# A change to a kernel

A Trainium2 kernel in raw Bass for eight cores. Each change is traced through the code before it is run; then its result is given, and at the end why.

## The inputs

The reference program's inputs, by name, type and shape, before any split over the cores:

~~~text
x: float32 [4, 512, 512]
ctx_1024: float32 [4, 512, 256]
L0_xattn_in_proj_w: float32 [512, 256]
L0_xattn_conv_w: float32 [512, 4]
L0_xattn_conv_b: float32 [512]
L0_xattn_x_proj_w: float32 [48, 512]
L0_xattn_dt_proj_w: float32 [512, 16]
L0_xattn_dt_proj_b: float32 [512]
L0_xattn_A_log: float32 [512, 16]
L0_xattn_D: float32 [512]
L0_ffn_lut: float32 [16]
L0_ffn_gate_idx: int32 [1376, 512]
L0_ffn_up_idx: int32 [1376, 512]
L0_ffn_down_idx: int32 [512, 1376]
~~~

## The kernel

This version passes the check below. Parts that the changes do not touch are left out, as marked.

~~~python
from contextlib import ExitStack
import concourse.bass as bass
import concourse.mybir as mybir
ALU = mybir.AluOpType
ACT = mybir.ActivationFunctionType
AX = mybir.AxisListType
F32 = mybir.dt.float32
F16 = mybir.dt.float16
I32 = mybir.dt.int32
I16 = mybir.dt.int16
P = 128
EPS = 1e-5
INTER = 1376
CORES = 8
def mamba_ffn(nc, ctx_t, x_gate, x_own, win_t, conv_w, conv_b, xproj_t, dt_t, dt_b, a_log, d_skip, lut_rep, shape_c,
              idx_gu, idx_dn, out):
    DM, L = ctx_t.shape
    DI = win_t.shape[1]
    DS = a_log.shape[1]
    DR = dt_t.shape[0]
    KC = conv_w.shape[1]
    NX = xproj_t.shape[1]
    TO, HID = x_own.shape
    ET, KM, TT, ST = DI // P, DM // P, TO // P, HID // P
    OWN = L - TO
    NLUT = 16
    NPAIR = NLUT // 2
    HALF = P // 2
    KG = HID // HALF
    JT = -(-INTER // P)
    NH = 2 * JT
    JD = 5
    NS = NH + JD
    TREE = JT - JD
    GRP = 2
    NGRP = DS // GRP
    DEC_RING = 3
    FAR, EVEN = 2, 6
    HSLOTS = 4
    YSLOTS = 3
    RING = 4
    ACT_LINES = (5, 3, 1, 6, 2, 4, 0)
    LINES = len(ACT_LINES)
    PLANES = NLUT // 2
    def rows(j):
        return min(P, INTER - j * P)
    def width(s):
        return KG * rows(s // 2) if s < NH else 2 * HID
    def gu_col(s):
        return sum(width(t) for t in range(s))
    def units(s):
        return [(c, min(512, width(s) - c)) for c in range(0, width(s), 512)]
    def unit_no(s):
        return sum(len(units(t)) for t in range(s))
    b_d = nc.dram_tensor("b_scratch", [DS, L], F32, kind="Internal").ap()
    ctx = ExitStack()
    with ctx:
        def sem(name):
            return ctx.enter_context(nc.semaphore(name))
        def sb(name, shape, dt=F32, stack=ctx):
            return stack.enter_context(nc.sbuf_tensor(name, shape, dt))
        bank = [ctx.enter_context(nc.psum_tensor(f"bank{i}", [P, 512], F32)) for i in range(8)]
# ... lines 63 to 66 left out
        x1 = sb("x1", [P, TT, HID])
        gz = sb("gz", [P, TT, DI])
        acc_d = sb("acc_d", [P, TT, DI])
        z_t = sb("z_t", [P, TT, DI])
        ct = sb("ct", [P, TT, DS])
# ... lines 72 to 77 left out
        ident, stripe = consts[:, 0:P], consts[:, P:2 * P]
# ... lines 79 to 81 left out
        lut_half, lut_all = lut_s[:, 0:NLUT // 2], lut_s[:, NLUT // 2:]
        lut_d = sb("lut_d", [P, NPAIR])
# ... lines 84 to 87 left out
        sc = sb("sc", [P, 8])
        out_scale, tanh_scale = sc[:, 0:1], sc[:, 1:2]
        half = sb("half", [P, ST])
        neg_ident = sb("neg_ident", [P, P], F16)
        stats = sb("stats", [P, ST, 6])
        mv = sb("mv", [P, ST, 2])
        zsc = sb("zsc", [P, 4, ST])
        stats2 = sb("stats2", [P, TT, 6])
        mv2 = sb("mv2", [P, TT, 2])
        nsc = sb("nsc", [P, 4, TT])
        zn = x1[:].rearrange("p a (b t) -> p (a b) t", t=TO)
        z_tanh = z_t[:].rearrange("p a (b t) -> p (a b) t", t=TO)
        with ExitStack() as before:
# ... lines 101 to 121 left out
        wd_hi, wd_lo = wd[:, :, 0, :], wd[:, :, 1, :]
        pair = sb("pair", [P, 2, NPAIR, HID])
        bit0 = sb("bit0", [P, 2, HID], I16)
        bits = sb("bits", [P, 3, HID], I16)
# ... lines 126 to 130 left out
        xn = sb("xn", [P, TT, KG, 2, HALF])
        xt_hi = sb("xt_hi", [P, KG, TO], F16)
        xt_lo = sb("xt_lo", [P, KG, TO], F16)
        g_tanh = sb("g_tanh", [P, RING, TO])
        q_gate = sb("q_gate", [P, RING, TO])
        h_hi = sb("h_hi", [P, JT, TO], F16)
        sb("under_planes", [P, PLANES * KG * P - TT * HID * 2 - KG * TO - 2 * RING * TO - JT * TO // 2])
        out_sb = sb("out_sb", [P, TT, HID])
        h_lo = sb("h_lo", [P, JT, TO], F16)
        names = """warm_ready cw_loaded cb_loaded vec_loaded consts_loaded lut_loaded xg_loaded proj_loaded
# ... lines 141 to 143 left out
            lnt_ready delta_ready du_ready ctt_ready ct_ready ud_ready ud_copied zstat zpow zn_ready ztanh_ready
            gz_ready gzt_ready gz_copied b_stored idx_cast planes_ready unit_ready unit_copied db_done dec_done scan_done
            ht_ready yp_ready y_even y_odd merged accd_done x1_ready fin_stat npow xn_ready xnt_ready xhi_ready
            xsub_ready xlo_ready negi_ready
            bit0_ready masks_ready pairs_act line_seven picked level wdhi_ready wdlo_ready gu_ready tanh_ready q_ready
            hs_ready hhi_ready hlo_ready dn_ready out_ready out_stored""".split()
        S = {name: sem(name) for name in names}
        idx_loaded = [sem(f"idx_loaded{i}") for i in range(2)]
        in_loaded = [sem(f"in_loaded{k}") for k in range(KM)]
# ... lines 153 to 155 left out
        DEC_BANK = (0, 1, 2)
        CONV_BANK = (7, 3, 4, 5)
        CONV_PE = 2
        XP_ORDER = (2, 0, 3, 1)
        U_ORDER = (2, 3, 0, 1)
        V_COUNT = {2: 1, 3: 2, 0: 4, 1: 6}
        WARM = 9
        GU_BANK = (7, 0, 1, 2)
        OUT_BANK = (3, 4)
        TURN_BANK = (3, 4)
        DECAY_BANK = (5, 6, 7)
        IN_SCAN = 2
        SCAN_STEPS = [min(NS, IN_SCAN + (n * (NS - IN_SCAN)) // (DS - 1)) for n in range(DS + 1)]
        assert SCAN_STEPS[DS] == NS
        GATES = ((), (0,), (1, 2), (3, 4), (5, 6), (7, 8), (9,), (10,))
        assert TREE == 6 and [j for g in GATES for j in g] == list(range(JT))
        def idx_count(s):
            return sum(16 if t < NH else 32 for t in range(s % 2, s + 1, 2))
        def decay_bank(n, et):
            return bank[DECAY_BANK[(n * ET + et) % DEC_RING]]
        @block.sync
        def _(sp):
            def load_idx(s):
                if s >= 2:
                    sp.wait_ge(S["idx_cast"], s - 1)
                if s < NH:
                    w = width(s)
                    sp.dma_start(idx_in[:, s % 2, 0:w], idx_gu[:, gu_col(s):gu_col(s) + w])\
                        .then_inc(idx_loaded[s % 2], 16)
                else:
                    j = s - NH
                    for side in range(2):
                        sp.dma_start(idx_in[side * HALF:(side + 1) * HALF, s % 2, :].rearrange("p (a h) -> p a h", a=2),
                                     idx_dn[:, j * HID:(j + 1) * HID].rearrange("(a p) h -> p a h", a=2))\
                            .then_inc(idx_loaded[s % 2], 16)
            for k in range(KM):
                sp.dma_start(ctx_sb[:, k, :], ctx_t[k * P:(k + 1) * P, :]).then_inc(in_loaded[k], 16)
                sp.dma_start(win_sb[:, k, :], win_t[k * P:(k + 1) * P, :]).then_inc(in_loaded[k], 16)
            sp.dma_start(xproj_sb[:], xproj_t.rearrange("(t p) k -> p t k", p=P)).then_inc(S["proj_loaded"], 16)
            sp.dma_start(dt_sb[:], dt_t).then_inc(S["proj_loaded"], 16)
            sp.wait_ge(in_loaded[KM - 1], 32)
            sp.dma_start(xg_sb[:], x_gate.rearrange("(s p) h -> p s h", p=P)).then_inc(S["xg_loaded"], 16)
            load_idx(0)
            load_idx(1)
            load_idx(2)
            sp.wait_ge(S["xdbl_copied"], 1)
            sp.dma_start(b_d, xdbl[DR:DR + DS, :]).then_inc(S["b_stored"], 16)
            sp.wait_ge(S["b_stored"], 16)
            sp.wait_ge(S["xp_ready"], ET)
            for g in range(NGRP):
                if g >= 2:
                    for s in range(SCAN_STEPS[(g - 2) * GRP], SCAN_STEPS[(g - 1) * GRP]):
                        if s + 2 < NS:
                            load_idx(s + 2)
                    sp.wait_ge(S["db_done"], (g - 1) * GRP)
                sp.dma_start(b_rows[:, g % 2], b_d[g * GRP:(g + 1) * GRP, :].partition_broadcast(P))\
                    .then_inc(b_loaded[g % 2], 16)
                if g == 1:
                    load_idx(3)
            for s in range(SCAN_STEPS[DS - 2 * GRP], NS - 2):
                load_idx(s + 2)
            sp.wait_ge(S["idx_cast"], NS)
            sp.dma_start(out_sb[:], x_own.rearrange("(c p) h -> p c h", p=P)).then_inc(S["x_loaded"], 16)
            for tt in range(TT):
                sp.wait_ge(S["out_ready"], tt + 1)
                sp.dma_start(out[tt * P:(tt + 1) * P, :], out_sb[:, tt, :]).then_inc(S["out_stored"], 16)
            sp.wait_ge(S["out_stored"], TT * 16)
        @block.gpsimd
        def _(pool):
            pool.memset(half[:], -0.5).then_inc(S["half_ready"], 1)
            for et in range(ET):
                pool.memset(xpad[:, et, 0:KC - 1], 0.0).then_inc(S["pad_zero"], 1)
# ... lines 228 to 232 left out
            pool.tensor_scalar(xproj_sb[:], xproj_sb[:], 0.5, 1.0, ALU.mult, ALU.mult).then_inc(S["proj_half"], 1)
            pool.wait_ge(S["vec_loaded"], 48)
            pool.tensor_scalar(d_half, vec[:, 2, :], 0.5, 1.0, ALU.mult, ALU.mult).then_inc(S["halves_ready"], 1)
            pool.tensor_scalar(neg_ident[:], ident, -1.0, 1.0, ALU.mult, ALU.mult).then_inc(S["negi_ready"], 1)
            pool.wait_ge(S["zstat"], ST + 3)
            pool.wait_ge(S["half_ready"], 1)
            pool.tensor_tensor(zsc[:, 2, :], zsc[:, 0, :], half[:], ALU.pow).then_inc(S["zpow"], 1)
            pool.wait_ge(S["zpow"], 1)
            pool.tensor_scalar(zsc[:, 3, :], zsc[:, 2, :], 0.5, 1.0, ALU.mult, ALU.mult).then_inc(S["zpow"], 1)
            pool.wait_ge(S["zpow"], 2)
            for st in range(ST):
                pool.tensor_scalar(zn[:, st, :], xg_sb[:, st, 0:TO], zsc[:, 1, st:st + 1], zsc[:, 3, st:st + 1],
                                   ALU.add, ALU.mult).then_inc(S["zn_ready"], 1)
            pool.dma_start(idx_d[:], idx_dn[:, JD * HID:].rearrange("p (j h) -> p j h", j=TREE)).then_inc(S["idxd_loaded"], 16)
            def state(n):
# ... lines 248 to 259 left out
            def add(n):
                pool.wait_ge(S["yp_ready"], (n + 1) * TT)
                if n == 0:
                    pool.wait_ge(S["ud_copied"], TT)
                if n % 2 == 0:
                    if n >= 2:
                        pool.wait_ge(S["y_even"], 16 * (n // 2))
                    pool.dma_start(acc_d[:], y_part[:, n % YSLOTS], accum_op=ALU.add).then_inc(S["y_even"], 16)
                else:
                    if n >= 5:
                        pool.wait_ge(S["y_odd"], 16 * ((n - 3) // 2))
                    pool.dma_start(z_t[:], y_part[:, n % YSLOTS], accum_op=ALU.add).then_inc(S["y_odd"], 16)
            def merge():
                pool.wait_ge(S["yp_ready"], (DS - 1) * TT)
                pool.wait_ge(S["planes_ready"], PLANES * NS)
                pool.wait_ge(S["y_odd"], 16 * (DS // 2 - 2))
                pool.tensor_tensor(z_t[:], z_t[:], y_part[:, (DS - 2) % YSLOTS], ALU.add).then_inc(S["merged"], 1)
                pool.wait_ge(S["merged"], 1)
                pool.wait_ge(S["y_even"], 16 * (DS // 2 - 1))
                pool.tensor_tensor(acc_d[:], acc_d[:], z_t[:], ALU.add).then_inc(S["merged"], 1)
            for n in range(1, DS):
                if n == DS - 1:
                    add(n - 2)
                state(n)
                if 2 <= n < DS - 1 and n != 3:
                    add(n - 2)
            merge()
            pool.wait_ge(S["fin_stat"], 4)
            pool.tensor_tensor(nsc[:, 2, :], nsc[:, 0, :], half[:, 0:TT], ALU.pow).then_inc(S["npow"], 1)
            pool.wait_ge(S["npow"], 1)
            pool.tensor_scalar(nsc[:, 3, :], nsc[:, 2, :], 256.0, 1.0, ALU.mult, ALU.mult).then_inc(S["npow"], 1)
        @block.scalar
        def _(act):
            act.dma_start(cw[:], conv_w.rearrange("(t p) k -> p t k", p=P)).then_inc(S["cw_loaded"], 16)
# ... lines 294 to 302 left out
            def copy_units(s):
                for i, (c, w) in enumerate(units(s)):
                    k = unit_no(s) + i
                    act.wait_ge(S["unit_ready"], k + 1)
                    if s < NH:
                        act.copy(w_gu[:, gu_col(s) + c:gu_col(s) + c + w], bank[DEC_BANK[k % 3]][:, 0:w])\
                            .then_inc(S["unit_copied"], 1)
                    else:
                        r = slice(i * HALF, (i + 1) * HALF)
                        act.copy(wd_hi[r, s - NH, :], bank[DEC_BANK[k % 3]][0:HALF, :])
                        act.copy(wd_lo[r, s - NH, :], bank[DEC_BANK[k % 3]][HALF:P, :]).then_inc(S["unit_copied"], 1)
            def cast(s):
                act.wait_ge(idx_loaded[s % 2], idx_count(s))
                if s >= 2:
                    act.wait_ge(S["planes_ready"], (s - 1) * PLANES)
                w = width(s)
                act.activation(idx_s[:, s % 2, 0:w], idx_in[:, s % 2, 0:w], ACT.Identity, bias=below)\
                    .then_inc(S["idx_cast"], 1)
            def decay(r):
                n, et = r // ET, r % ET
                if r >= DEC_RING:
                    act.wait_ge(S["scan_done"], r - DEC_RING + 1)
                if n == 0:
                    act.wait_ge(S["delta_ready"], et + 1)
                act.activation(decay_bank(n, et)[:], delta[:, et, :], ACT.Exp,
                               scale=neg_a[:, et, n:n + 1]).then_inc(S["dec_done"], 1)
# ... lines 329 to 397 left out
            for n in range(DS):
# ... lines 399 to 403 left out
                if n == 1:
                    for tt in range(TT):
                        act.wait_ge(S["gzt_ready"], tt + 1)
                        act.copy(gz[:, tt, :], bank[TURN_BANK[tt]][:]).then_inc(S["gz_copied"], 1)
                if n:
                    for s in range(SCAN_STEPS[n - 1], SCAN_STEPS[n]):
                        copy_units(s)
                        if s + 2 < NS:
                            cast(s + 2)
                if n + 1 < DS:
                    for r in range((n + 1) * ET, (n + 1) * ET + DEC_RING):
                        decay(r)
                    weigh(n)
            def lines(j):
                act.wait_ge(S["bit0_ready"], j + 1)
                if j < 2:
                    act.wait_ge(S["ht_ready"], (DS - 2 + 2 * j) * TT)
                for k in ACT_LINES:
                    if j >= 2 and k == 6:
                        act.wait_ge(S["picked"], 2 * (j - 1))
                    if j >= 2 and k == 4:
                        act.wait_ge(S["level"], j - 1)
                    if j >= 2 and k == 0:
                        act.wait_ge(S["wdlo_ready"], j - 1)
                    act.activation(pair[:, j % 2, k, :], bit0[:, j % 2, :], ACT.Identity, scale=lut_d[:, k:k + 1],
                                   bias=lut_all[:, 2 * k:2 * k + 1]).then_inc(S["pairs_act"], 1)
            def high_down(j):
                act.wait_ge(S["level"], j + 1)
                if j == 0:
                    act.wait_ge(S["scan_done"], DS * ET)
                    act.wait_ge(S["merged"], 2)
                act.copy(wd_hi[:, JD + j, :], pair[:, j % 2, 0, :]).then_inc(S["wdhi_ready"], 1)
            def gate(j):
                r = rows(j)
                act.wait_ge(S["gu_ready"], j + 1)
                if j >= RING:
                    act.wait_ge(S["q_ready"], j - RING + 1)
                act.activation(g_tanh[0:r, j % RING, :], bank[GU_BANK[j % 4]][0:r, 0:TO], ACT.Tanh,
                               scale=tanh_scale[0:r, :]).then_inc(S["tanh_ready"], 1)
            def high_h(j):
                r = rows(j)
                act.wait_ge(S["hs_ready"], j + 1)
                act.copy(h_hi[0:r, j, :], q_gate[0:r, j % RING, :]).then_inc(S["hhi_ready"], 1)
            lines(0)
            lines(1)
            for g in range(KG // 2):
                act.wait_ge(S["xnt_ready"], g + 1)
                act.copy(xt_hi[:, 2 * g:2 * g + 2, :], bank[3 + g][:].rearrange("p (a t) -> p a t", t=TO))\
                    .then_inc(S["xhi_ready"], 1)
            for g in range(KG // 2):
                act.wait_ge(S["xsub_ready"], g + 1)
                act.copy(xt_lo[:, 2 * g:2 * g + 2, :], bank[3 + g][:].rearrange("p (a t) -> p a t", t=TO))\
                    .then_inc(S["xlo_ready"], 1)
            for j in range(TREE):
                for i in GATES[j]:
                    gate(i)
                high_down(j)
                if j:
                    for i in GATES[j - 1]:
                        high_h(i)
                if j + 2 < TREE:
                    lines(j + 2)
            for j in range(TREE, TREE + 2):
                for i in GATES[j]:
                    gate(i)
                for i in GATES[j - 1]:
                    high_h(i)
            high_h(JT - 1)
        @block.vector
        def _(dve):
            dve.memset(warm[:], 0.0).then_inc(S["warm_ready"], 1)
# ... lines 475 to 516 left out
            def take(i):
                et = U_ORDER[i]
                dve.wait_ge(S["vh_ready"], V_COUNT[et])
                dve.scalar_tensor_tensor(u_sb[:, et, :], v_tanh[:, et, :], 1.0, delta[:, et, :],
                                         ALU.add, ALU.mult).then_inc(S["u_ready"], 1)
# ... lines 522 to 587 left out
            def scans(n):
                dve.wait_ge(S["db_done"], n + 1)
                for et in range(ET):
                    dve.wait_ge(S["dec_done"], n * ET + et + 1)
                    dve.tensor_tensor_scan(h[:, n % HSLOTS, et, :], decay_bank(n, et)[:],
                                           h[:, n % HSLOTS, et, :], 0.0, ALU.mult, ALU.add).then_inc(S["scan_done"], 1)
            def last_output(n):
                dve.wait_ge(S["merged"], 2)
                dve.wait_ge(S["ct_ready"], 1)
                for tt in range(TT):
                    dve.wait_ge(S["ht_ready"], n * TT + tt + 1)
                    dve.scalar_tensor_tensor(acc_d[:, tt, :], bank[TURN_BANK[tt]][:], ct[:, tt, n:n + 1],
                                             acc_d[:, tt, :], ALU.mult, ALU.add).then_inc(S["accd_done"], 1)
            for n in range(DS):
                scans(n)
                if n == 0:
                    dve.wait_ge(S["ztanh_ready"], 1)
                    dve.scalar_tensor_tensor(zn, z_tanh, 1.0, zn, ALU.add, ALU.mult).then_inc(S["gz_ready"], 1)
                for s in range(SCAN_STEPS[n], SCAN_STEPS[n + 1]):
                    planes(s)
            def lowest_bit(j):
                if j == 0:
                    dve.wait_ge(S["idxd_loaded"], 16)
                    dve.wait_ge(S["db_done"], DS)
                if j >= 2:
                    dve.wait_ge(S["pairs_act"], (j - 1) * LINES)
                dve.tensor_scalar(bit0[:, j % 2, :], idx_d[:, j, :], 1, None, ALU.bitwise_and)\
                    .then_inc(S["bit0_ready"], 1)
            def line_seven(j):
                dve.wait_ge(S["bit0_ready"], j + 1)
                if j < 2:
                    dve.wait_ge(S["ht_ready"], (DS - 2 + 2 * j) * TT)
                else:
                    dve.wait_ge(S["picked"], 2 * (j - 2) + 1)
                dve.tensor_scalar(pair[:, j % 2, NPAIR - 1, :], bit0[:, j % 2, :], lut_d[:, NPAIR - 1:NPAIR],
                                  lut_all[:, NLUT - 2:NLUT - 1], ALU.mult, ALU.add).then_inc(S["line_seven"], 1)
            def low_down(j):
                dve.wait_ge(S["wdhi_ready"], j + 1)
                dve.tensor_tensor(wd_lo[:, JD + j, :], pair[:, j % 2, 0, :], wd_hi[:, JD + j, :], ALU.subtract)\
                    .then_inc(S["wdlo_ready"], 1)
            def mask(j, i):
                if j >= 1:
                    if i < 2:
                        dve.wait_ge(S["picked"], 2 * (j - 1) + i + 1)
                    else:
                        dve.wait_ge(S["level"], j)
                dve.tensor_scalar(bits[:, i, :], idx_d[:, j, :], 2 << i, None, ALU.bitwise_and)\
                    .then_inc(S["masks_ready"], 1)
            def select(j):
                dve.wait_ge(S["pairs_act"], (j + 1) * LINES)
                dve.wait_ge(S["line_seven"], j + 1)
                for i, inc in ((0, S["picked"]), (1, S["picked"]), (2, S["level"])):
                    k = NPAIR >> (i + 1)
                    dst = pair[:, j % 2].rearrange("p (k two r) w -> p k two r w", two=2, r=1 << i)
                    dve.wait_ge(S["masks_ready"], 3 * j + i + 1)
                    if i:
                        dve.wait_ge(S["picked"], 2 * j + i)
                    dve.copy_predicated(dst[:, :, 0, 0, :], bits[:, i:i + 1, :].to_broadcast([P, k, HID]),
                                        dst[:, :, 1, 0, :]).then_inc(inc, 1)
                    if i == 0 and j + 2 < TREE:
                        lowest_bit(j + 2)
                        line_seven(j + 2)
                    if i and j + 1 < TREE:
                        mask(j + 1, i - 1)
            def gate(j):
                r = rows(j)
                dve.wait_ge(S["tanh_ready"], j + 1)
                if j >= RING:
                    dve.wait_ge(S["hlo_ready"], j - RING + 1)
                dve.scalar_tensor_tensor(q_gate[0:r, j % RING, :], g_tanh[0:r, j % RING, :], 1.0,
                                         bank[GU_BANK[j % 4]][0:r, 0:TO], ALU.add, ALU.mult).then_inc(S["q_ready"], 1)
                dve.wait_ge(S["q_ready"], j + 1)
                dve.scalar_tensor_tensor(q_gate[0:r, j % RING, :], bank[GU_BANK[j % 4]][0:r, TO:2 * TO], 2.0 ** -42,
                                         q_gate[0:r, j % RING, :], ALU.mult, ALU.mult).then_inc(S["hs_ready"], 1)
            def low_h(j):
                r = rows(j)
                dve.wait_ge(S["hhi_ready"], j + 1)
                dve.tensor_tensor(h_lo[0:r, j, :], q_gate[0:r, j % RING, :], h_hi[0:r, j, :], ALU.subtract)\
                    .then_inc(S["hlo_ready"], 1)
            lowest_bit(0)
            line_seven(0)
            last_output(DS - 1)
            lowest_bit(1)
            line_seven(1)
            dve.wait_ge(S["accd_done"], TT)
            dve.wait_ge(S["gzt_ready"], TT)
            dve.wait_ge(S["gz_copied"], TT)
            for tt in range(TT):
                dve.tensor_tensor(x1[:, tt], acc_d[:, tt], gz[:, tt], ALU.mult).then_inc(S["x1_ready"], 1)
            dve.wait_ge(S["x_loaded"], 16)
            for tt in range(TT):
                dve.wait_ge(S["x1_ready"], TT + tt)
                dve.tensor_tensor(x1[:, tt], x1[:, tt], out_sb[:, tt], ALU.add).then_inc(S["x1_ready"], 1)
                if tt == 0:
                    for i in range(3):
                        mask(0, i)
                dve.wait_ge(S["x1_ready"], TT + tt + 1)
                m = dve.bn_stats(stats2[:, tt, :], x1[:, tt, :])
            m.then_inc(S["fin_stat"], 1)
            dve.wait_ge(S["fin_stat"], 1)
            for tt in range(TT):
                m = dve.bn_aggr(mv2[:, tt, :], stats2[:, tt, :])
            m.then_inc(S["fin_stat"], 1)
            dve.wait_ge(S["fin_stat"], 2)
            dve.tensor_scalar(nsc[:, 0, :], mv2[:, :, 1], EPS, None, ALU.add).then_inc(S["fin_stat"], 1)
            dve.tensor_scalar(nsc[:, 1, :], mv2[:, :, 0], -1.0, None, ALU.mult).then_inc(S["fin_stat"], 1)
            dve.wait_ge(S["npow"], 2)
            dve.wait_ge(S["unit_ready"], unit_no(NS))
            for tt in range(TT):
                dve.tensor_scalar(xn[:, tt], x1[:, tt].rearrange("p (g w) -> p g w", w=HALF).unsqueeze(2)
                                  .broadcast_to([P, KG, 2, HALF]), nsc[:, 1, tt:tt + 1], nsc[:, 3, tt:tt + 1],
                                  ALU.add, ALU.mult).then_inc(S["xn_ready"], 1)
            select(0)
            mask(1, 2)
            low_down(0)
            for j in range(1, TREE):
                select(j)
                for i in GATES[j]:
                    gate(i)
                if j + 1 < TREE:
                    mask(j + 1, 2)
                low_down(j)
                for i in GATES[j - 1]:
                    low_h(i)
            for j in range(TREE, TREE + 2):
                for i in GATES[j]:
                    gate(i)
                for i in GATES[j - 1]:
                    low_h(i)
            low_h(JT - 1)
            for tt in range(TT):
                dve.wait_ge(S["dn_ready"], tt + 1)
                dve.scalar_tensor_tensor(out_sb[:, tt, :], bank[OUT_BANK[tt]][:], out_scale, x1[:, tt, :],
                                         ALU.mult, ALU.add).then_inc(S["out_ready"], 1)
        @block.tensor
        def _(pe):
# ... lines 724 to 782 left out
            def turn_gate(tt):
                pe.wait_ge(S["gz_ready"], 1)
                pe.wait_ge(S["yp_ready"], tt + 1)
                for st in range(ST):
                    m = pe.transpose(bank[TURN_BANK[tt]][:, st * P:(st + 1) * P], zn[:, st, tt * P:(tt + 1) * P], ident)
                m.then_inc(S["gzt_ready"], 1)
# ... lines 789 to 802 left out
            for n in range(DS):
# ... lines 804 to 806 left out
                if n == 0:
                    for tt in range(TT):
                        turn_gate(tt)
            pe.wait_ge(S["accd_done"], TT)
            pe.wait_ge(S["xn_ready"], TT)
            for g in range(KG // 2):
                for i in range(2 * TT):
                    a, tt = i // TT, i % TT
                    m = pe.matmul(bank[3 + g][:, i * P:(i + 1) * P],
                                  xn[:, tt, 2 * g + a].rearrange("p two w -> p (two w)"), ident, is_transpose=True,
                                  start=(i == 0), stop=(i == 2 * TT - 1))
                m.then_inc(S["xnt_ready"], 1)
            pe.wait_ge(S["negi_ready"], 1)
            for g in range(KG // 2):
                pe.wait_ge(S["xhi_ready"], g + 1)
                pe.matmul(bank[3 + g][:], neg_ident[:], xt_hi[:, 2 * g:2 * g + 2, :].rearrange("p a t -> p (a t)"),
                          start=False, stop=True, skip_group_check=True).then_inc(S["xsub_ready"], 1)
            def gate_up(j):
                r = rows(j)
                if j == 0:
                    pe.wait_ge(S["unit_copied"], unit_no(NS))
                if j >= 4:
                    pe.wait_ge(S["hs_ready"], j - 3)
                for part in range(2):
                    c0 = gu_col(2 * j + part)
                    for g in range(KG):
                        if j == 0 and part == 0:
                            pe.wait_ge(S["xlo_ready"], g // 2 + 1)
                        for i, v in enumerate((xt_hi, xt_lo)):
                            m = pe.matmul(bank[GU_BANK[j % 4]][0:r, part * TO:(part + 1) * TO],
                                          w_gu[:, c0 + g * r:c0 + (g + 1) * r], v[:, g, :],
                                          start=(g == 0 and i == 0), stop=(g == KG - 1 and i == 1))
                m.then_inc(S["gu_ready"], 1)
            def down(j):
                r = rows(j)
                pe.wait_ge(S["hlo_ready"], j + 1)
                if j >= JD:
                    pe.wait_ge(S["wdlo_ready"], j - JD + 1)
                if j == 0:
                    pe.wait_ge(S["xlo_ready"], KG // 2)
                for tt in range(TT):
                    toks = slice(tt * P, (tt + 1) * P)
                    for i, (v, w) in enumerate(((h_hi, wd_hi), (h_lo, wd_hi), (h_hi, wd_lo))):
                        m = pe.matmul(bank[OUT_BANK[tt]][:], v[0:r, j, toks], w[0:r, j, :],
                                      start=(j == 0 and i == 0), stop=(j == JT - 1 and i == 2))
                    if j == JT - 1:
                        m.then_inc(S["dn_ready"], 1)
            for j in range(JT):
                gate_up(j)
                if j >= 4:
                    down(j - 4)
            for j in range(JT - 4, JT):
                down(j)
def build(nc, shapes):
    args = [nc.dram_tensor(f"in_{k}", shape, dt, kind="ExternalInput").ap() for k, shape, dt in shapes]
    out = nc.dram_tensor("out_0", [256, 512], F32, kind="ExternalOutput").ap()
    mamba_ffn(nc, *args, out)
def kernel(x, ctx_1024, L0_xattn_in_proj_w, L0_xattn_conv_w, L0_xattn_conv_b, L0_xattn_x_proj_w,
# ... lines 865 to 869 left out
    part, half = 128, 64
    def lay(a):
        return np.ascontiguousarray(np.asarray(a))
# ... lines 873 to 875 left out
    gate, up, down = lay(L0_ffn_gate_idx), lay(L0_ffn_up_idx), lay(L0_ffn_down_idx)
# ... lines 877 to 890 left out
    lut_rep = lay(np.concatenate([np.concatenate([np.tile(lut[:nl], (half, 1)), np.tile(lut[nl:], (half, 1))], axis=0),
                                  np.tile(lut, (part, 1))], axis=1))
# ... lines 893 to 910 left out
        cols = np.concatenate([np.arange(h * own, (h + 1) * own), np.arange((1 - h) * own, (2 - h) * own)])
# ... lines 912 to 925 left out
~~~

## The check

Each version is built for the chip and then run in the instruction-level simulator with its race detector on. The run must end, and the outputs must be finite and agree with the reference within bounds. A version can fail by a data race, a semaphore race, a deadlock, NaN or inf, wrong values, a read of memory that it has not written, or a refusal by the build. The simulator fills memory that was never written with NaN and refuses most reads of bytes that still belong to an earlier tile.

## Change 1, to the kernel above

~~~diff
--- before.py
+++ after.py
@@ -88,13 +88,12 @@
         sc = sb("sc", [P, 8])
         out_scale, tanh_scale = sc[:, 0:1], sc[:, 1:2]
         half = sb("half", [P, ST])
-        neg_ident = sb("neg_ident", [P, P], F16)
         stats = sb("stats", [P, ST, 6])
         mv = sb("mv", [P, ST, 2])
         zsc = sb("zsc", [P, 4, ST])
         stats2 = sb("stats2", [P, TT, 6])
         mv2 = sb("mv2", [P, TT, 2])
-        nsc = sb("nsc", [P, 4, TT])
+        nsc = sb("nsc", [P, 3, TT])
         zn = x1[:].rearrange("p a (b t) -> p (a b) t", t=TO)
         z_tanh = z_t[:].rearrange("p a (b t) -> p (a b) t", t=TO)
         with ExitStack() as before:
@@ -144,7 +143,7 @@
             lnt_ready delta_ready du_ready ctt_ready ct_ready ud_ready ud_copied zstat zpow zn_ready ztanh_ready
             gz_ready gzt_ready gz_copied b_stored idx_cast planes_ready unit_ready unit_copied db_done dec_done scan_done
             ht_ready yp_ready y_even y_odd merged accd_done x1_ready fin_stat npow xn_ready xnt_ready xhi_ready
-            xsub_ready xlo_ready negi_ready
+            xlo_ready
             bit0_ready masks_ready pairs_act line_seven picked level wdhi_ready wdlo_ready gu_ready tanh_ready q_ready
             hs_ready hhi_ready hlo_ready dn_ready out_ready out_stored""".split()
         S = {name: sem(name) for name in names}
@@ -167,8 +166,10 @@
         IN_SCAN = 2
         SCAN_STEPS = [min(NS, IN_SCAN + (n * (NS - IN_SCAN)) // (DS - 1)) for n in range(DS + 1)]
         assert SCAN_STEPS[DS] == NS
-        GATES = ((), (0,), (1, 2), (3, 4), (5, 6), (7, 8), (9,), (10,))
-        assert TREE == 6 and [j for g in GATES for j in g] == list(range(JT))
+        GATES = ((0,), (1, 2), (3, 4), (5,), (6, 7), (8, 9), (10,))
+        assert len(GATES) == TREE + 1 and [j for g in GATES for j in g] == list(range(JT))
+        def early(n):
+            return max(0, SCAN_STEPS[n + 1] - SCAN_STEPS[n] - 1)
         def idx_count(s):
             return sum(16 if t < NH else 32 for t in range(s % 2, s + 1, 2))
         def decay_bank(n, et):
@@ -216,10 +217,13 @@
                 load_idx(s + 2)
             sp.wait_ge(S["idx_cast"], NS)
             sp.dma_start(out_sb[:], x_own.rearrange("(c p) h -> p c h", p=P)).then_inc(S["x_loaded"], 16)
-            for tt in range(TT):
-                sp.wait_ge(S["out_ready"], tt + 1)
-                sp.dma_start(out[tt * P:(tt + 1) * P, :], out_sb[:, tt, :]).then_inc(S["out_stored"], 16)
-            sp.wait_ge(S["out_stored"], TT * 16)
+            sp.wait_ge(S["out_ready"], 2)
+            sp.dma_start(out[0:P, :], out_sb[:, 0, :]).then_inc(S["out_stored"], 16)
+            for c in range(2):
+                cols = slice(c * (HID // 2), (c + 1) * (HID // 2))
+                sp.wait_ge(S["out_ready"], 3 + c)
+                sp.dma_start(out[P:TO, cols], out_sb[:, 1, cols]).then_inc(S["out_stored"], 16)
+            sp.wait_ge(S["out_stored"], 3 * 16)
         @block.gpsimd
         def _(pool):
             pool.memset(half[:], -0.5).then_inc(S["half_ready"], 1)
@@ -233,7 +237,6 @@
             pool.tensor_scalar(xproj_sb[:], xproj_sb[:], 0.5, 1.0, ALU.mult, ALU.mult).then_inc(S["proj_half"], 1)
             pool.wait_ge(S["vec_loaded"], 48)
             pool.tensor_scalar(d_half, vec[:, 2, :], 0.5, 1.0, ALU.mult, ALU.mult).then_inc(S["halves_ready"], 1)
-            pool.tensor_scalar(neg_ident[:], ident, -1.0, 1.0, ALU.mult, ALU.mult).then_inc(S["negi_ready"], 1)
             pool.wait_ge(S["zstat"], ST + 3)
             pool.wait_ge(S["half_ready"], 1)
             pool.tensor_tensor(zsc[:, 2, :], zsc[:, 0, :], half[:], ALU.pow).then_inc(S["zpow"], 1)
@@ -284,10 +287,23 @@
                 if 2 <= n < DS - 1 and n != 3:
                     add(n - 2)
             merge()
-            pool.wait_ge(S["fin_stat"], 4)
-            pool.tensor_tensor(nsc[:, 2, :], nsc[:, 0, :], half[:, 0:TT], ALU.pow).then_inc(S["npow"], 1)
-            pool.wait_ge(S["npow"], 1)
-            pool.tensor_scalar(nsc[:, 3, :], nsc[:, 2, :], 256.0, 1.0, ALU.mult, ALU.mult).then_inc(S["npow"], 1)
+            for tt in range(TT):
+                pool.wait_ge(S["fin_stat"], 6 * tt + 6)
+                pool.tensor_tensor(nsc[:, 2, tt:tt + 1], nsc[:, 0, tt:tt + 1], half[:, tt:tt + 1], ALU.pow)\
+                    .then_inc(S["npow"], 1)
+            def low_down(j):
+                pool.wait_ge(S["wdhi_ready"], j + 1)
+                pool.tensor_tensor(wd_lo[:, JD + j, :], pair[:, j % 2, 0, :], wd_hi[:, JD + j, :], ALU.subtract)\
+                    .then_inc(S["wdlo_ready"], 1)
+            def low_h(j):
+                r = rows(j)
+                pool.wait_ge(S["hhi_ready"], j + 1)
+                pool.tensor_tensor(h_lo[0:r, j, :], q_gate[0:r, j % RING, :], h_hi[0:r, j, :], ALU.subtract)\
+                    .then_inc(S["hlo_ready"], 1)
+            for j in range(TREE):
+                low_down(j)
+                for i in GATES[j]:
+                    low_h(i)
         @block.scalar
         def _(act):
             act.dma_start(cw[:], conv_w.rearrange("(t p) k -> p t k", p=P)).then_inc(S["cw_loaded"], 16)
@@ -406,7 +422,7 @@
                         act.wait_ge(S["gzt_ready"], tt + 1)
                         act.copy(gz[:, tt, :], bank[TURN_BANK[tt]][:]).then_inc(S["gz_copied"], 1)
                 if n:
-                    for s in range(SCAN_STEPS[n - 1], SCAN_STEPS[n]):
+                    for s in range(SCAN_STEPS[n - 1] + early(n - 1), SCAN_STEPS[n]):
                         copy_units(s)
                         if s + 2 < NS:
                             cast(s + 2)
@@ -414,19 +430,19 @@
                     for r in range((n + 1) * ET, (n + 1) * ET + DEC_RING):
                         decay(r)
                     weigh(n)
-            def lines(j):
-                act.wait_ge(S["bit0_ready"], j + 1)
-                if j < 2:
-                    act.wait_ge(S["ht_ready"], (DS - 2 + 2 * j) * TT)
-                for k in ACT_LINES:
-                    if j >= 2 and k == 6:
-                        act.wait_ge(S["picked"], 2 * (j - 1))
-                    if j >= 2 and k == 4:
-                        act.wait_ge(S["level"], j - 1)
-                    if j >= 2 and k == 0:
-                        act.wait_ge(S["wdlo_ready"], j - 1)
-                    act.activation(pair[:, j % 2, k, :], bit0[:, j % 2, :], ACT.Identity, scale=lut_d[:, k:k + 1],
-                                   bias=lut_all[:, 2 * k:2 * k + 1]).then_inc(S["pairs_act"], 1)
+                    for s in range(SCAN_STEPS[n], SCAN_STEPS[n] + early(n)):
+                        copy_units(s)
+                        if s + 2 < NS:
+                            cast(s + 2)
+            def line(j, k):
+                if j >= 2 and k == 6:
+                    act.wait_ge(S["picked"], 2 * (j - 1))
+                if j >= 2 and k == 4:
+                    act.wait_ge(S["level"], j - 1)
+                if j >= 2 and k == 0:
+                    act.wait_ge(S["wdlo_ready"], j - 1)
+                act.activation(pair[:, j % 2, k, :], bit0[:, j % 2, :], ACT.Identity, scale=lut_d[:, k:k + 1],
+                               bias=lut_all[:, 2 * k:2 * k + 1]).then_inc(S["pairs_act"], 1)
             def high_down(j):
                 act.wait_ge(S["level"], j + 1)
                 if j == 0:
@@ -444,31 +460,36 @@
                 r = rows(j)
                 act.wait_ge(S["hs_ready"], j + 1)
                 act.copy(h_hi[0:r, j, :], q_gate[0:r, j % RING, :]).then_inc(S["hhi_ready"], 1)
-            lines(0)
-            lines(1)
+            act.wait_ge(S["bit0_ready"], 1)
+            act.wait_ge(S["ht_ready"], (DS - 2) * TT)
+            for k in ACT_LINES:
+                line(0, k)
+            act.wait_ge(S["bit0_ready"], 2)
+            act.wait_ge(S["ht_ready"], DS * TT)
+            for k in ACT_LINES[:3]:
+                line(1, k)
             for g in range(KG // 2):
                 act.wait_ge(S["xnt_ready"], g + 1)
                 act.copy(xt_hi[:, 2 * g:2 * g + 2, :], bank[3 + g][:].rearrange("p (a t) -> p a t", t=TO))\
                     .then_inc(S["xhi_ready"], 1)
-            for g in range(KG // 2):
-                act.wait_ge(S["xsub_ready"], g + 1)
-                act.copy(xt_lo[:, 2 * g:2 * g + 2, :], bank[3 + g][:].rearrange("p (a t) -> p a t", t=TO))\
-                    .then_inc(S["xlo_ready"], 1)
+            for k in ACT_LINES[3:]:
+                line(1, k)
             for j in range(TREE):
                 for i in GATES[j]:
                     gate(i)
                 high_down(j)
-                if j:
-                    for i in GATES[j - 1]:
-                        high_h(i)
                 if j + 2 < TREE:
-                    lines(j + 2)
-            for j in range(TREE, TREE + 2):
+                    act.wait_ge(S["bit0_ready"], j + 3)
+                    for k in ACT_LINES[:2]:
+                        line(j + 2, k)
                 for i in GATES[j]:
-                    gate(i)
-                for i in GATES[j - 1]:
                     high_h(i)
-            high_h(JT - 1)
+                if j + 2 < TREE:
+                    for k in ACT_LINES[2:]:
+                        line(j + 2, k)
+            for i in GATES[TREE]:
+                gate(i)
+                high_h(i)
         @block.vector
         def _(dve):
             dve.memset(warm[:], 0.0).then_inc(S["warm_ready"], 1)
@@ -591,13 +612,6 @@
                     dve.wait_ge(S["dec_done"], n * ET + et + 1)
                     dve.tensor_tensor_scan(h[:, n % HSLOTS, et, :], decay_bank(n, et)[:],
                                            h[:, n % HSLOTS, et, :], 0.0, ALU.mult, ALU.add).then_inc(S["scan_done"], 1)
-            def last_output(n):
-                dve.wait_ge(S["merged"], 2)
-                dve.wait_ge(S["ct_ready"], 1)
-                for tt in range(TT):
-                    dve.wait_ge(S["ht_ready"], n * TT + tt + 1)
-                    dve.scalar_tensor_tensor(acc_d[:, tt, :], bank[TURN_BANK[tt]][:], ct[:, tt, n:n + 1],
-                                             acc_d[:, tt, :], ALU.mult, ALU.add).then_inc(S["accd_done"], 1)
             for n in range(DS):
                 scans(n)
                 if n == 0:
@@ -621,10 +635,6 @@
                     dve.wait_ge(S["picked"], 2 * (j - 2) + 1)
                 dve.tensor_scalar(pair[:, j % 2, NPAIR - 1, :], bit0[:, j % 2, :], lut_d[:, NPAIR - 1:NPAIR],
                                   lut_all[:, NLUT - 2:NLUT - 1], ALU.mult, ALU.add).then_inc(S["line_seven"], 1)
-            def low_down(j):
-                dve.wait_ge(S["wdhi_ready"], j + 1)
-                dve.tensor_tensor(wd_lo[:, JD + j, :], pair[:, j % 2, 0, :], wd_hi[:, JD + j, :], ALU.subtract)\
-                    .then_inc(S["wdlo_ready"], 1)
             def mask(j, i):
                 if j >= 1:
                     if i < 2:
@@ -633,22 +643,24 @@
                         dve.wait_ge(S["level"], j)
                 dve.tensor_scalar(bits[:, i, :], idx_d[:, j, :], 2 << i, None, ALU.bitwise_and)\
                     .then_inc(S["masks_ready"], 1)
-            def select(j):
-                dve.wait_ge(S["pairs_act"], (j + 1) * LINES)
-                dve.wait_ge(S["line_seven"], j + 1)
-                for i, inc in ((0, S["picked"]), (1, S["picked"]), (2, S["level"])):
-                    k = NPAIR >> (i + 1)
-                    dst = pair[:, j % 2].rearrange("p (k two r) w -> p k two r w", two=2, r=1 << i)
-                    dve.wait_ge(S["masks_ready"], 3 * j + i + 1)
-                    if i:
-                        dve.wait_ge(S["picked"], 2 * j + i)
-                    dve.copy_predicated(dst[:, :, 0, 0, :], bits[:, i:i + 1, :].to_broadcast([P, k, HID]),
-                                        dst[:, :, 1, 0, :]).then_inc(inc, 1)
-                    if i == 0 and j + 2 < TREE:
-                        lowest_bit(j + 2)
-                        line_seven(j + 2)
-                    if i and j + 1 < TREE:
-                        mask(j + 1, i - 1)
+            def select(j, i):
+                k = NPAIR >> (i + 1)
+                dst = pair[:, j % 2].rearrange("p (k two r) w -> p k two r w", two=2, r=1 << i)
+                if i == 0:
+                    dve.wait_ge(S["pairs_act"], (j + 1) * LINES)
+                    dve.wait_ge(S["line_seven"], j + 1)
+                else:
+                    dve.wait_ge(S["picked"], 2 * j + i)
+                dve.wait_ge(S["masks_ready"], 3 * j + i + 1)
+                dve.copy_predicated(dst[:, :, 0, 0, :], bits[:, i:i + 1, :].to_broadcast([P, k, HID]),
+                                    dst[:, :, 1, 0, :]).then_inc(S["level"] if i == 2 else S["picked"], 1)
+                if i == 0 and j + 2 < TREE:
+                    lowest_bit(j + 2)
+                    line_seven(j + 2)
+                if i and j + 1 < TREE:
+                    mask(j + 1, i - 1)
+                if i == 2 and j + 1 < TREE:
+                    mask(j + 1, 2)
             def gate(j):
                 r = rows(j)
                 dve.wait_ge(S["tanh_ready"], j + 1)
@@ -659,65 +671,62 @@
                 dve.wait_ge(S["q_ready"], j + 1)
                 dve.scalar_tensor_tensor(q_gate[0:r, j % RING, :], bank[GU_BANK[j % 4]][0:r, TO:2 * TO], 2.0 ** -42,
                                          q_gate[0:r, j % RING, :], ALU.mult, ALU.mult).then_inc(S["hs_ready"], 1)
-            def low_h(j):
+            def last_low_h(j):
                 r = rows(j)
                 dve.wait_ge(S["hhi_ready"], j + 1)
                 dve.tensor_tensor(h_lo[0:r, j, :], q_gate[0:r, j % RING, :], h_hi[0:r, j, :], ALU.subtract)\
                     .then_inc(S["hlo_ready"], 1)
             lowest_bit(0)
             line_seven(0)
-            last_output(DS - 1)
             lowest_bit(1)
-            line_seven(1)
-            dve.wait_ge(S["accd_done"], TT)
-            dve.wait_ge(S["gzt_ready"], TT)
+            for i in range(3):
+                mask(0, i)
+            dve.wait_ge(S["merged"], 2)
+            dve.wait_ge(S["ct_ready"], 1)
             dve.wait_ge(S["gz_copied"], TT)
-            for tt in range(TT):
-                dve.tensor_tensor(x1[:, tt], acc_d[:, tt], gz[:, tt], ALU.mult).then_inc(S["x1_ready"], 1)
             dve.wait_ge(S["x_loaded"], 16)
             for tt in range(TT):
-                dve.wait_ge(S["x1_ready"], TT + tt)
-                dve.tensor_tensor(x1[:, tt], x1[:, tt], out_sb[:, tt], ALU.add).then_inc(S["x1_ready"], 1)
-                if tt == 0:
-                    for i in range(3):
-                        mask(0, i)
-                dve.wait_ge(S["x1_ready"], TT + tt + 1)
-                m = dve.bn_stats(stats2[:, tt, :], x1[:, tt, :])
-            m.then_inc(S["fin_stat"], 1)
-            dve.wait_ge(S["fin_stat"], 1)
-            for tt in range(TT):
-                m = dve.bn_aggr(mv2[:, tt, :], stats2[:, tt, :])
-            m.then_inc(S["fin_stat"], 1)
-            dve.wait_ge(S["fin_stat"], 2)
-            dve.tensor_scalar(nsc[:, 0, :], mv2[:, :, 1], EPS, None, ALU.add).then_inc(S["fin_stat"], 1)
-            dve.tensor_scalar(nsc[:, 1, :], mv2[:, :, 0], -1.0, None, ALU.mult).then_inc(S["fin_stat"], 1)
-            dve.wait_ge(S["npow"], 2)
+                step = 6 * tt
+                dve.wait_ge(S["ht_ready"], (DS - 1) * TT + tt + 1)
+                dve.scalar_tensor_tensor(acc_d[:, tt, :], bank[TURN_BANK[tt]][:], ct[:, tt, DS - 1:DS],
+                                         acc_d[:, tt, :], ALU.mult, ALU.add).then_inc(S["accd_done"], 1)
+                dve.wait_ge(S["accd_done"], tt + 1)
+                dve.tensor_tensor(x1[:, tt], acc_d[:, tt], gz[:, tt], ALU.mult).then_inc(S["fin_stat"], 1)
+                dve.wait_ge(S["fin_stat"], step + 1)
+                dve.tensor_tensor(x1[:, tt], x1[:, tt], out_sb[:, tt], ALU.add).then_inc(S["fin_stat"], 1)
+                dve.wait_ge(S["fin_stat"], step + 2)
+                dve.bn_stats(stats2[:, tt, :], x1[:, tt, :]).then_inc(S["fin_stat"], 1)
+                dve.wait_ge(S["fin_stat"], step + 3)
+                dve.bn_aggr(mv2[:, tt, :], stats2[:, tt, :]).then_inc(S["fin_stat"], 1)
+                dve.wait_ge(S["fin_stat"], step + 4)
+                dve.tensor_scalar(nsc[:, 0, tt:tt + 1], mv2[:, tt, 1:2], EPS, 2.0 ** -16, ALU.add, ALU.mult)\
+                    .then_inc(S["fin_stat"], 1)
+                dve.tensor_scalar(nsc[:, 1, tt:tt + 1], mv2[:, tt, 0:1], -1.0, None, ALU.mult)\
+                    .then_inc(S["fin_stat"], 1)
             dve.wait_ge(S["unit_ready"], unit_no(NS))
             for tt in range(TT):
+                dve.wait_ge(S["npow"], tt + 1)
                 dve.tensor_scalar(xn[:, tt], x1[:, tt].rearrange("p (g w) -> p g w", w=HALF).unsqueeze(2)
-                                  .broadcast_to([P, KG, 2, HALF]), nsc[:, 1, tt:tt + 1], nsc[:, 3, tt:tt + 1],
+                                  .broadcast_to([P, KG, 2, HALF]), nsc[:, 1, tt:tt + 1], nsc[:, 2, tt:tt + 1],
                                   ALU.add, ALU.mult).then_inc(S["xn_ready"], 1)
-            select(0)
-            mask(1, 2)
-            low_down(0)
-            for j in range(1, TREE):
-                select(j)
+            select(0, 0)
+            for g in range(KG // 2):
+                dve.wait_ge(S["xhi_ready"], g + 1)
+                dve.tensor_tensor(xt_lo[:, 2 * g:2 * g + 2, :], bank[3 + g][:].rearrange("p (a t) -> p a t", t=TO),
+                                  xt_hi[:, 2 * g:2 * g + 2, :], ALU.subtract).then_inc(S["xlo_ready"], 1)
+            line_seven(1)
+            for j in range(TREE):
+                for i in range(1 if j == 0 else 0, 3):
+                    select(j, i)
                 for i in GATES[j]:
                     gate(i)
-                if j + 1 < TREE:
-                    mask(j + 1, 2)
-                low_down(j)
-                for i in GATES[j - 1]:
-                    low_h(i)
-            for j in range(TREE, TREE + 2):
-                for i in GATES[j]:
-                    gate(i)
-                for i in GATES[j - 1]:
-                    low_h(i)
-            low_h(JT - 1)
-            for tt in range(TT):
+            for i in GATES[TREE]:
+                gate(i)
+                last_low_h(i)
+            for c in range(2 * TT):
+                tt, cols = c // 2, slice((c % 2) * (HID // 2), (c % 2 + 1) * (HID // 2))
                 dve.wait_ge(S["dn_ready"], tt + 1)
-                dve.scalar_tensor_tensor(out_sb[:, tt, :], bank[OUT_BANK[tt]][:], out_scale, x1[:, tt, :],
+                dve.scalar_tensor_tensor(out_sb[:, tt, cols], bank[OUT_BANK[tt]][:, cols], out_scale, x1[:, tt, cols],
                                          ALU.mult, ALU.add).then_inc(S["out_ready"], 1)
         @block.tensor
         def _(pe):
@@ -808,19 +817,15 @@
                     for tt in range(TT):
                         turn_gate(tt)
             pe.wait_ge(S["accd_done"], TT)
-            pe.wait_ge(S["xn_ready"], TT)
-            for g in range(KG // 2):
-                for i in range(2 * TT):
-                    a, tt = i // TT, i % TT
-                    m = pe.matmul(bank[3 + g][:, i * P:(i + 1) * P],
-                                  xn[:, tt, 2 * g + a].rearrange("p two w -> p (two w)"), ident, is_transpose=True,
-                                  start=(i == 0), stop=(i == 2 * TT - 1))
-                m.then_inc(S["xnt_ready"], 1)
-            pe.wait_ge(S["negi_ready"], 1)
-            for g in range(KG // 2):
-                pe.wait_ge(S["xhi_ready"], g + 1)
-                pe.matmul(bank[3 + g][:], neg_ident[:], xt_hi[:, 2 * g:2 * g + 2, :].rearrange("p a t -> p (a t)"),
-                          start=False, stop=True, skip_group_check=True).then_inc(S["xsub_ready"], 1)
+            for tt in range(TT):
+                pe.wait_ge(S["xn_ready"], tt + 1)
+                for g in range(KG // 2):
+                    for a in range(2):
+                        m = pe.matmul(bank[3 + g][:, (a * TT + tt) * P:(a * TT + tt + 1) * P],
+                                      xn[:, tt, 2 * g + a].rearrange("p two w -> p (two w)"), ident, is_transpose=True,
+                                      start=(tt == 0 and a == 0), stop=(tt == TT - 1 and a == 1))
+                    if tt == TT - 1:
+                        m.then_inc(S["xnt_ready"], 1)
             def gate_up(j):
                 r = rows(j)
                 if j == 0:
@@ -837,26 +842,31 @@
                                           w_gu[:, c0 + g * r:c0 + (g + 1) * r], v[:, g, :],
                                           start=(g == 0 and i == 0), stop=(g == KG - 1 and i == 1))
                 m.then_inc(S["gu_ready"], 1)
-            def down(j):
+            def down(j, tt):
                 r = rows(j)
+                toks = slice(tt * P, (tt + 1) * P)
+                for i, (v, w) in enumerate(((h_hi, wd_hi), (h_lo, wd_hi), (h_hi, wd_lo))):
+                    m = pe.matmul(bank[OUT_BANK[tt]][:], v[0:r, j, toks], w[0:r, j, :],
+                                  start=(j == 0 and i == 0), stop=(j == JT - 1 and i == 2))
+                if j == JT - 1:
+                    m.then_inc(S["dn_ready"], 1)
+            def down_waits(j):
                 pe.wait_ge(S["hlo_ready"], j + 1)
                 if j >= JD:
                     pe.wait_ge(S["wdlo_ready"], j - JD + 1)
                 if j == 0:
                     pe.wait_ge(S["xlo_ready"], KG // 2)
-                for tt in range(TT):
-                    toks = slice(tt * P, (tt + 1) * P)
-                    for i, (v, w) in enumerate(((h_hi, wd_hi), (h_lo, wd_hi), (h_hi, wd_lo))):
-                        m = pe.matmul(bank[OUT_BANK[tt]][:], v[0:r, j, toks], w[0:r, j, :],
-                                      start=(j == 0 and i == 0), stop=(j == JT - 1 and i == 2))
-                    if j == JT - 1:
-                        m.then_inc(S["dn_ready"], 1)
             for j in range(JT):
                 gate_up(j)
                 if j >= 4:
-                    down(j - 4)
-            for j in range(JT - 4, JT):
-                down(j)
+                    down_waits(j - 4)
+                    for tt in range(TT):
+                        down(j - 4, tt)
+            for tt in range(TT):
+                for j in range(JT - 4, JT):
+                    if tt == 0:
+                        down_waits(j)
+                    down(j, tt)
 def build(nc, shapes):
     args = [nc.dram_tensor(f"in_{k}", shape, dt, kind="ExternalInput").ap() for k, shape, dt in shapes]
     out = nc.dram_tensor("out_0", [256, 512], F32, kind="ExternalOutput").ap()
~~~

### Trace

1. Hunks in order.
   - `neg_ident` and row 3 of `nsc` go; semaphores `xsub_ready`, `negi_ready` go.
   - `GATES` has 7 groups; `early(n)` is new.
   - SP stores `out_sb` in three DMAs, waiting on `out_ready` 2, 3, 4.
   - Pool: one pow per `tt` on `nsc`; takes `low_down` (`wd_lo`, `wdlo_ready`) and `low_h` (`h_lo`, `hlo_ready`) for `GATES[0..5]`.
   - ACT: some `copy_units`/`cast` move earlier; `lines` split into `line(j, k)`; `xt_lo` copies go; `high_h` follows its own group.
   - DVE: final output, norm and statistics per `tt` on `fin_stat`; masks earlier; `select(j, i)`; `xt_lo` by subtraction from bank 3+g; `line_seven(1)` later; `last_low_h`; output in four pieces.
   - PE: transposes by `tt` outermost; subtract matmuls go; `down(j, tt)` with `down_waits`.

2. Sizes. HID = 512, TO = 256, TT = 2, KG = 8. `z_t` [P, 2, DI] viewed as ST = 4 rows of 256 gives DI = 512 and ET = 4. JT = 11, NH = 22, JD = 5, NS = 27, TREE = 6. DS = 16 is assumed where a schedule is run. Buffers only shrink.

3. Statistics. For `tt` = 0 `fin_stat` goes 1 (mult), 2 (add), 3 (`bn_stats`), 4 (`bn_aggr`), 5 and 6 (`nsc` rows 0, 1). Pool waits `6 * tt + 6` = 6, then 12. For `tt` = 1 DVE waits 7, 8, 9, 10. The factor 2^-16 under pow -0.5 gives 256, replacing the removed `256.0`. DVE's `npow` wait of `tt + 1` covers row 2, and row 1 through Pool's wait of 6. Row 3 has no remaining reader.

4. Are waits lost with `last_output`? `merged` 2, `ct_ready`, `ht_ready` (DS-1)*2+tt+1 and `gz_copied` all remain. `gz_copied` 2 needs ACT to have passed `gzt_ready` 2, so dropping the latter loses nothing. PE's `accd_done` 2 still guards banks 3 and 4.

5. Transposes. In bank 3+g the order is columns 0, 256, 128, 384 (in 128-wide blocks), with `start` only on the first. The first clears the bank's bits, and later ones land on clear columns and overwrite, as the Trainium skill's PSUM page states. Column `(a * TT + tt) * P` fits the view `p (a t)`. `xnt_ready` comes from the last write of each bank.

6. `xt_lo`: DVE waits `xhi_ready` g+1, then reads bank 3+g (its only PSUM input) and `xt_hi`. ACT has finished that bank. `gate_up(0)` waits `xlo_ready` g//2+1 and `down_waits(0)` waits 4 before bank 3 is overwritten. In value it is the same difference as before.

7. Masks move ahead of `merged`. Might `bits` cover live bytes? `lowest_bit(0)` has already waited `db_done` DS, and adjacent `bit0` is written under that wait. What lies under `bits` is in the omitted allocations, so this stays undecided. Counts are 1..3 at `j` = 0, then 4, 5, 6 from `select(0,1)` and `select(0,2)`, as `3 * j + i + 1` expects.

8. `line_seven` order. `select(0, 0)` issues `line_seven(2)` before `line_seven(1)`, so `select(1, 0)`'s wait of 2 is met by numbers 0 and 2. Is number 1 then unfinished? It is issued on the same queue before `select(0, 1)`; `select(0, 2)` waits `picked` 2, raised by that later instruction. The Trainium skill's PSUM page calls the VectorE queue strict FIFO, so number 1 has finished by then. `bit0` slot 0 is rewritten only after `pairs_act` 7 and `line_seven` 1.

9. Tree lines. `line(2, 6)` waits `picked` 2, `line(2, 4)` `level` 1, `line(2, 0)` `wdlo_ready` 1. Lines 5, 3, 1 follow `high_down(0)`, which waited `level` 1, so `select(0, 0)` is over. The last trip, `j` = 5 lines, is issued in ACT's trip 3 and needs `wdlo_ready` 4, from Pool's trip 3 after `wdhi_ready` 4. No cycle.

10. `early`. `SCAN_STEPS` starts 2, 3, 5, 7, 8, 10, so `early` is 0, 1, 1, 0, 1. At n = 1, ACT copies s = 3 and casts 5; SP issues `load_idx(5)` after `idx_cast` 4, already met. At n = 4, `cast(10)` needs a load that SP issues after `db_done` 4. At n = 15, steps 26 to 26 are left. `planes` and PE's `decode` placement are left out and not guessed at.

11. Gate ring. DVE `gate(4)` waits `hlo_ready` 1, from Pool after `hhi_ready` 1, so `q_gate` slot 0 is free. `gate_up(9)` follows `down(4)`, which waits `hlo_ready` 5, raised in Pool's trip 2. `gate(9)` on DVE needs 6, from trip 3. `high_down(5)` needs `level` 6, and `select(5, 2)` precedes DVE's gates 8 and 9. Progress holds.

12. Who raises `hlo_ready`? Pool, for j = 0..9 (`GATES[0..5]`), and DVE, for j = 10, by `last_low_h(10)`. Does DVE's increment follow all ten of Pool's? DVE's own waits before it are `hlo_ready` 7 (`gate(10)`, `j - RING + 1`), `tanh_ready` 11, `q_ready` 11 and `hhi_ready` 11.

13. `hhi_ready` 11 says ACT has done `high_h(0..10)`, not that Pool has read them. ACT's `gate(10)` waits `gu_ready` 11 and `q_ready` 7; `gate_up(10)` waits `hs_ready` 7 and follows `down(5)`, which needs `hlo_ready` 6. ACT's line waits on `wdlo_ready` reach at most 4. None requires Pool's `low_down(5)`, `low_h(7)`, `low_h(8)` or `low_h(9)`.

14. Consequence: with Pool having finished j = 0..8, nine increments, DVE's makes ten. `down_waits(9)` waits `hlo_ready` 10 and passes, and `down(9, 0)` reads `h_lo[0:r, 9, toks]` while `low_h(9)` may still be writing. The waits for 8 and 9 (`down(7)`, `down(8)`) have the same hole. The wait of 7 is safe, since DVE raised nothing before seeing 7 itself. The engines are unsynchronised, so DVE's increment has no place in Pool's order. Before the change all eleven came from DVE in order.

15. Remaining places. `wdlo_ready` comes from Pool alone and `xlo_ready` from DVE alone. `out_ready` rises 1..4 and SP's waits of 2, 3, 4 match the pieces stored. `dn_ready` 1 follows bank 3's last matmul while PE works on bank 4. Pool's new operands are all in SBUF.

16. Weighing: arithmetic, banks and progress hold. The fault met first is `hlo_ready`, counted by two engines with no order between Pool's last increments and DVE's one, so waits 8 to 10 can be met by the wrong increment. On usual timing Pool may finish first and values come out right, but the missing order exists on every schedule. The unordered `h_lo` read follows from it. The forecast is a semaphore race, with a data-race report on the same bytes second.

Verdict before the run: it fails with a semaphore race (chance of passing: 7 in 100).

### Result

The version failed with a semaphore race.

~~~text
SemaphoreRace: DVE (I-1679) increments semaphore 181:hlo_ready from 10 to 11 and is not ordered after PE (I-3137)'s wait for it >= 8, which can be met by Pool (I-293) (incremented it to 8) and also by this update: on hardware the wait may pass after either.
~~~

## Trying a fix

Steps 12 to 14 found this: Pool raises `hlo_ready` to 8, DVE's `last_low_h(10)` raises it from 10 to 11, and PE waits for 8. The repair must order DVE's increment after Pool's tenth; a wait in `last_low_h` does so and keeps the engine split.

~~~diff
--- before.py
+++ after.py
@@ -673,4 +673,5 @@
                                          q_gate[0:r, j % RING, :], ALU.mult, ALU.mult).then_inc(S["hs_ready"], 1)
             def last_low_h(j):
+                dve.wait_ge(S["hlo_ready"], j)
                 r = rows(j)
                 dve.wait_ge(S["hhi_ready"], j + 1)
~~~

With `j` = 10, DVE waits for all ten Pool increments, so PE's waits of 8, 9 and 10 can be met only by Pool, and 11 needs both engines. The new risk is a cycle, but Pool's `low_h(9)` needs only `level` 6 and `hs_ready` 10, which DVE raises before `last_low_h(10)`. The final output pieces follow the reported point and may hide another fault, though their printed counts agree. Chance of passing: 90 in 100.

The patched version passed the check.

The pass confirms the forecast, in the simulator and not on a chip. The patch cures the fault. It gives up the overlap of `last_low_h(10)` with Pool's last `low_h` calls. "Must order" is too strong: a semaphore of DVE's own, or `low_h(10)` on Pool, would also do. "Needs only" is false: `low_h(9)` waits for `hhi_ready` 10 and follows `low_down(5)`'s wait for `wdhi_ready` 6, both ACT's counts.

## Why change 1 failed

For a wait for at least a count, an increment that the wait did not count is safe when it is ordered after the wait, or after the increments that the wait counted. The message reports one ordered after neither. Before the change one engine raised the whole count in its own order, which protected these lines.

A chip could be harmed: the code lets a down matmul read `h_lo` before Pool has written it. That outcome was not run.

The trace in hindsight. The forecast was right, and by the real cause. Step 12 decided it by asking who raises `hlo_ready`; steps 13 and 14 hold as well.

Step 7 left the bytes under `bits` undecided, and step 10 used step 2's assumption that DS = 16 and left `planes` and `decode` unseen. The patched version keeps both arrangements and passed the check. The same pass covers step 8's argument about `line_seven`, in the simulator only.

The second fault named, the unordered read of `h_lo`, follows from the same increment. The patched version does not have it.

To carry over. When more than one engine raises a counted semaphore, list every incrementer. For each wait by count, check that every increment the wait did not count is ordered after the wait, or after the increments that it counted. Giving the odd increment its own semaphore also settles it.
